# A change to a kernel

A Trainium2 kernel in raw Bass. Each change is traced through the code before it is run; then its result is given, and at the end why.

## The inputs

The reference program's inputs, by name, type and shape:

~~~text
x: float32 [1354, 128]
adj: int32 [1354, 1354]
L0_gnn_W: float32 [128, 128]
L0_gnn_a: float32 [256, 1]
L0_ffn_Wg: float32 [128, 8]
L0_ffn_bg: float32 [8]
L0_ffn_bias: float32 [8]
L0_ffn_W1: float32 [8, 128, 256]
L0_ffn_b1: float32 [8, 256]
L0_ffn_W2: float32 [8, 256, 128]
L0_ffn_b2: float32 [8, 128]
L1_gnn_W0: float32 [128, 128]
L1_gnn_W1: float32 [128, 128]
L1_gnn_a1: float32 [256, 1]
L1_gnn_W2: float32 [128, 128]
L1_gnn_a2: float32 [256, 1]
L1_gnn_W3: float32 [128, 128]
L1_gnn_a3: float32 [256, 1]
L1_ffn_router_w1: float32 [128, 64]
L1_ffn_router_b1: float32 [64]
L1_ffn_router_w2: float32 [64, 6]
L1_ffn_router_b2: float32 [6]
L1_ffn_expert_w1: float32 [6, 128, 128]
L1_ffn_expert_b1: float32 [6, 128]
L1_ffn_expert_w2: float32 [6, 128, 128]
L1_ffn_expert_b2: float32 [6, 128]
L1_ffn_expert_w3: float32 [6, 128, 128]
L1_ffn_expert_b3: float32 [6, 128]
L2_gnn_W: float32 [128, 128]
L2_gnn_a: float32 [64, 1]
L2_gnn_gamma: float32 [128]
L2_gnn_beta: float32 [128]
L2_ffn_weight: float32 [128, 128]
L2_ffn_bias: float32 [128]
L3_gnn_W: float32 [128, 128]
L3_gnn_a: float32 [256, 1]
L3_ffn_gate_w: float32 [128, 16]
L3_ffn_gate_b: float32 [16]
L3_ffn_w1: float32 [16, 128, 256]
L3_ffn_w2: float32 [16, 128, 256]
L3_ffn_w3: float32 [16, 256, 128]
~~~

## The kernel

This version passes the check below. Parts that the changes do not touch are left out, as marked.

~~~python
from contextlib import ExitStack
import concourse.bass as bass
from concourse import mybir
F32 = mybir.dt.float32
F32R = mybir.dt.float32r
BF16 = mybir.dt.bfloat16
I32 = mybir.dt.int32
U32 = mybir.dt.uint32
ALU = mybir.AluOpType
ACT = mybir.ActivationFunctionType
AX_X = mybir.AxisListType.X
P = 128
D = 128
LN_EPS = 1e-5
BANK = 512
AW = D + 2
SLOTS = 3
GATS = [("G0", 0.2), ("G1a", 0.01), ("G1b", 0.01), ("G1c", 0.01), ("G2", None), ("G3", 0.2)]
# ... lines 19 to 25 stand in the diff
    NT = -(-N // P)
    NP = NT * P
    LAST = N - (NT - 1) * P
    CHUNKS = [(c, min(BANK, NP - c)) for c in range(0, NP, BANK)]
    NCH = len(CHUNKS)
    GROUPS = [(b, b * SLOTS, min(SLOTS, NT - b * SLOTS)) for b in range(-(-NT // SLOTS))]
    NG = len(GROUPS)
    TPB = BANK // P
    assert NT % 2 == 1 and LAST < P
    EXPERTS_BEFORE = [sum(e for e, _ in MOES[:f]) for f in range(len(MOES))]
    with ExitStack() as ctx:
        def sb(name, shape, dt=F32):
            return ctx.enter_context(nc.sbuf_tensor(name, shape, dt))
        def sem(name):
            return ctx.enter_context(nc.semaphore(name))
        x = sb("x", [P, NT, D])
        xn = sb("xn", [P, NT, D])
        inT = sb("inT", [P, NP])
        maskT = sb("maskT", [P, NT, NP], BF16)
        mask_nat = [sb(f"mask_nat{b}", [P, NP], BF16) for b in range(2)]
# ... lines 46 to 57 left out
        w_ext = sb("w_ext", [P, len(GATS), D + 1])
        a_row = [[sb(f"a_row{g}_{h}", [P, D]) for h in range(2)] for g in range(len(GATS))]
        wa = sb("wa", [P, len(GATS), 2])
        wa_rep = [[sb(f"wa_rep{g}_{h}", [P, P]) for h in range(2)] for g in range(len(GATS))]
        dot_junk = sb("dot_junk", [P, D])
        w0 = sb("w0", [P, D])
        wh = sb("wh", [P, NT, AW])
# ... lines 65 to 68 left out
        f1_pos = sb("f1_pos", [P, NP])
        low = [sb(f"low{b}", [P, NP]) for b in range(2)]
        prob = [sb(f"prob{b}", [P, NP]) for b in range(2)]
        adj_i = [buf[:, 0:N].bitcast(I32) for buf in low]
        count_junk = f1_pos[:, 0:NP // 2].bitcast(BF16)[:, 0:N]
        inv_sum = sb("inv_sum", [P, NT])
        hp = sb("hp", [P, NT, D])
        hp_exp = sb("hp_exp", [P, NT, D])
        gate_w = [sb("gate_w0", [P, 8]), sb("gate_w1", [64, 6]), sb("gate_w2", [P, 16])]
        gate_b = [sb(f"gate_b{f}", [P, e]) for f, (e, _) in enumerate(MOES)]
# ... lines 79 to 81 left out
        router_h = sb("router_h", [64, NP])
# ... lines 83 to 86 left out
        top_at = sb("top_at", [P, NT, 8], U32)
        top_at_f = sb("top_at_f", [P, NT, 8])
        top_w = sb("top_w", [P, NT, 4])
        disp = sb("disp", [P, NT, 16])
        disp_2 = sb("disp_2", [P, NT, 16])
# ... lines 92 to 107 stand in the diff
        gamma = sb("gamma", [P, D])
        beta = sb("beta", [P, D])
        ps = ctx.enter_context(nc.psum_tensor("ps", [P, 8, BANK], F32))
        TILE_BANKS, ROW_BANKS, MISC = 0, 4, 7
        def tiles_in(bank, n, width):
            return ps[:, bank, 0:n * width].rearrange("p (s w) -> p s w", w=width)
        def row_bank(c):
            return ps[:, ROW_BANKS + c, 0:CHUNKS[c][1]]
        def tile_out(t):
            return ps[:, t // TPB, (t % TPB) * P:(t % TPB + 1) * P]
        def cols(t):
            return slice(t * P, (t + 1) * P)
        x_in = sem("x_in")
# ... lines 121 to 126 stand in the diff
        dve_done = sem("dve_done")
        act_done = sem("act_done")
        pad_cleared = sem("pad_cleared")
        adj_used = sem("adj_used")
        mask_made = sem("mask_made")
        degree_made = sem("degree_made")
        mask_turned = sem("mask_turned")
        mask_copied = sem("mask_copied")
# ... lines 135 to 139 left out
        inT_made = sem("inT_made")
# ... lines 141 to 150 left out
        prob_made = sem("prob_made")
        prob_used = sem("prob_used")
        att_made = sem("att_made")
# ... lines 154 to 162 left out
        disp_turned = sem("disp_turned")
        dispT_made = sem("dispT_made")
        bias_made = sem("bias_made")
        bias_added = sem("bias_added")
# ... lines 167 to 178 stand in the diff
        y_made = sem("y_made")
        y_used = sem("y_used")
        expert_used = sem("expert_used")
        lin_made = sem("lin_made")
        INPUTS = {name: i for i, name in enumerate(
            ["G0", "F0", "G1n", "G1a", "G1b", "G1c", "F1", "G2", "F2", "G3", "F3"])}
        TOKENS = {name: i for i, name in enumerate(
            ["G0", "F0", "G1n", "G1b", "G1c", "F1", "G2", "F2", "G3", "F3"])}
# ... lines 187 to 189 left out
        def row(name, lo, hi):
            ap = io[name]
            flat = ap.rearrange("a b -> (a b)") if len(ap.shape) == 2 else ap
            return flat[lo:hi].rearrange("(o n) -> o n", o=1).to_broadcast([P, hi - lo])
        param_loads = []
        for g, (w, a) in enumerate(GAT_PARAMS):
            param_loads.append((w_ext[:, g, 0:D], io[w]))
            if a:
                param_loads.append((a_row[g][0][:], row(a, 0, D)))
                param_loads.append((a_row[g][1][:], row(a, D, 2 * D)))
        param_loads += [
            (w0[:], io["L1_gnn_W0"]),
            (gate_w[0][:], io["L0_ffn_Wg"]), (gate_w[1][:], io["L1_ffn_router_w2"]),
            (gate_w[2][:], io["L3_ffn_gate_w"]),
            (gate_b[0][:], row("L0_ffn_bg", 0, 8)), (gate_b_more[:], row("L0_ffn_bias", 0, 8)),
            (gate_b[1][:], row("L1_ffn_router_b2", 0, 6)), (gate_b[2][:], row("L3_ffn_gate_b", 0, 16)),
            (router_w1[:], io["L1_ffn_router_w1"]),
            (router_b1[:], io["L1_ffn_router_b1"].rearrange("(p o) -> p o", o=1)),
            (bias_out[0][:], io["L0_ffn_b2"]), (bias_out[1][:], io["L1_ffn_expert_b3"]),
            (lin_wT[:], io["L2_ffn_weight"]), (lin_b[:], row("L2_ffn_bias", 0, D)),
            (gamma[:], row("L2_gnn_gamma", 0, D)), (beta[:], row("L2_gnn_beta", 0, D)),
        ]
# ... lines 212 to 233 stand in the diff
            sp.dma_start(x[:, 0:NT - 1, :], io["x"][0:(NT - 1) * P, :].rearrange("(t p) d -> p t d", p=P)).then_inc(x_in, 16)
            sp.wait_ge(pad_cleared, 1)
            sp.dma_start(x[0:LAST, NT - 1, :], io["x"][(NT - 1) * P:N, :]).then_inc(x_in, 16)
            for t in range(NT):
                rows = P if t < NT - 1 else LAST
                if t >= 2:
                    sp.wait_ge(adj_used, t - 1)
                if t == NT - 1:
# ... lines 242 to 256 stand in the diff
            sp.wait_ge(y_used, sum(e for e, _ in MOES))
            sp.dma_start(io["out"][0:(NT - 1) * P, :].rearrange("(t p) d -> p t d", p=P), x[:, 0:NT - 1, :]).then_inc(out_stored, 16)
            sp.dma_start(io["out"][(NT - 1) * P:N, :], x[0:LAST, NT - 1, :]).then_inc(out_stored, 16)
            sp.wait_ge(out_stored, 32)
        @block.gpsimd
        def _(pool):
# ... lines 263 to 274 left out
            pool.affine_select(out=ident[:], in_=ident[:], compare_op=ALU.not_equal, fill=1.0, base=0,
                               pattern=[[-1, P]], channel_multiplier=1)
            pool.affine_select(out=ident_h[:], in_=ident_h[:], compare_op=ALU.not_equal, fill=1.0, base=0,
                               pattern=[[-1, P]], channel_multiplier=1)
            pool.affine_select(out=real[:], in_=real[:], compare_op=ALU.is_gt, fill=0.0, base=N,
                               pattern=[[-P, NT]], channel_multiplier=-1)
            pool.affine_select(out=count[:], in_=count[:], compare_op=ALU.not_equal, fill=float(N), base=-N,
                               pattern=[[P, NT]], channel_multiplier=1)
            pool.iota(iota_e[:], pattern=[[1, 16]], base=0, channel_multiplier=0,
                      allow_small_or_imprecise_dtypes=True).then_inc(consts_made, 1)
            for dst, src in param_loads:
                pool.dma_start(dst, src).then_inc(params_in, 16)
            def rsqrt(n):
                pool.wait_ge(var_made, n)
                pool.tensor_tensor(rstd[:], var_eps[:], minus_half[:], ALU.pow).then_inc(rstd_made, 1)
# ... lines 290 to 309 stand in the diff
                rsqrt(n)
                if stage in ("F0", "F1", "F3"):
                    mixture(("F0", "F1", "F3").index(stage))
        @block.tensor
        def _(pe):
            def turn_masks():
                for t in range(NT):
                    half = 2 * (t % 2)
                    pe.wait_ge(mask_made, t + 1)
                    if t >= 2:
                        pe.wait_ge(mask_copied, t - 1)
                    out = ps[:, half:half + 2, :].rearrange("p b n -> p (b n)").bitcast(BF16)
                    for j in range(NT):
                        m = pe.transpose(out[:, cols(j)], mask_nat[t % 2][:, cols(j)], ident_h[:])
                    m.then_inc(mask_turned, 1)
            def rows_from_tiles(tiles):
                for c, (c0, w) in enumerate(CHUNKS):
                    for t in range(c0 // P, (c0 + w) // P):
                        m = pe.transpose(ps[:, ROW_BANKS + c, (t % TPB) * P:(t % TPB + 1) * P], tiles[:, t, :], ident[:])
# ... lines 329 to 332 left out
            def wait_input(name):
                pe.wait_ge(inT_made, NCH * (INPUTS[name] + 1))
            def attention(g):
                name, alpha = GATS[g]
                wait_input(name)
                a = SCORED.index(g) if alpha is not None else None
                if alpha is not None:
                    for c, (c0, w) in enumerate(CHUNKS):
                        w = min(w, N - c0)
                        m = pe.matmul(ps[:, ROW_BANKS + c, 0:w], wa_rep[g][1][:], inT[:, c0:c0 + w], start=True, stop=True)
                    m.then_inc(f2_made, 1)
                pe.wait_ge(sum_made, g + 1)
                for b, t0, n in GROUPS:
                    for t in range(t0, t0 + n):
                        m = pe.matmul(ps[:, b, (t - t0) * AW:(t - t0) * AW + D + 1], inT[:, cols(t)], w_ext[:, g, :],
                                      start=True, stop=True)
                    m.then_inc(wh_made, 1)
                if alpha is not None:
                    pe.wait_ge(f2_max_made, a + 1)
                    for c, (c0, w) in enumerate(CHUNKS):
                        m = pe.matmul(row_bank(c), wa_rep[g][0][:], inT[:, c0:c0 + w], start=True, stop=True)
# ... lines 354 to 373 stand in the diff
                    neighbours(2 * k + 2, 0)
                neighbours(NT - 2, 1)
                neighbours(NT - 1, 0, last=True)
            def mixture(f):
                E, kind = MOES[f]
                base = EXPERTS_BEFORE[f]
                wait_input(f"F{[0, 1, 3][f]}")
                if kind == "relu2":
                    for c, (c0, w) in enumerate(CHUNKS):
                        m = pe.matmul(ps[0:64, ROW_BANKS + c, 0:w], router_w1[:], inT[:, c0:c0 + w], start=True, stop=True)
                    m.then_inc(router_rows, 1)
                    pe.wait_ge(router_h_made, 1)
                src = router_h if kind == "relu2" else inT
# ... lines 387 to 396 stand in the diff
                def units(e, b, which, first=False):
                    if 0 in which:
                        pe.wait_ge(in_w_split, base + e + 1)
                    for u in which:
                        half, c = divmod(u, NCH)
                        c0, w = CHUNKS[c]
                        if not (first and u < ring):
                            pe.wait_ge(hid_made, UNITS * (base + e) + u - ring + 1)
# ... lines 405 to 421 stand in the diff
                        pe.wait_ge(bias_added, f + 1)
                    halves = (1,) if kind == "relu2" else (0, 1)
# ... lines 424 to 441 stand in the diff
                    for c, (c0, w) in enumerate(CHUNKS):
                        for t in range(c0 // P, (c0 + w) // P):
                            m = pe.transpose(ps[0:E, c, (t % TPB) * P:(t % TPB + 1) * P], disp[:, t, 0:E], ident[:])
                    m.then_inc(disp_turned, 1)
                    pe.wait_ge(dispT_made, f + 1)
# ... lines 447 to 463 stand in the diff
            pe.wait_ge(weights_made, 1)
            pe.wait_ge(mask_copied, NT)
            attention(0)
            normed_rows("F0")
# ... lines 468 to 470 left out
            for c, (c0, w) in enumerate(CHUNKS):
                pe.matmul(row_bank(c), w0[:], inT[:, c0:c0 + w], start=True, stop=True).then_inc(rows_made, 1)
            attention(1)
            for g, name in ((2, "G1b"), (3, "G1c")):
                pe.wait_ge(xn_made, TOKENS[name] + 1)
                rows_from_tiles(hp)
                attention(g)
            normed_rows("F1")
# ... lines 479 to 483 left out
            for t in range(NT):
                m = pe.matmul(tile_out(t), inT[:, cols(t)], lin_wT[:], start=True, stop=True)
# ... lines 486 to 488 left out
            normed_rows("F3")
            mixture(2)
        @block.scalar
        def _(act):
            chain = 0
            def copy_rows(name):
                for c, (c0, w) in enumerate(CHUNKS):
                    act.wait_ge(rows_made, NCH * INPUTS[name] + c + 1)
                    act.activation(inT[:, c0:c0 + w], row_bank(c), ACT.Copy).then_inc(inT_made, 1)
            def attention(g):
                _, alpha = GATS[g]
                for b, t0, n in GROUPS:
                    act.wait_ge(wh_made, NG * g + b + 1)
                    act.activation(wh[:, t0:t0 + n, 0:D + 1], tiles_in(b, n, AW)[:, :, 0:D + 1], ACT.Copy).then_inc(wh_copied, 1)
                if alpha is not None:
                    a = SCORED.index(g)
                    act.wait_ge(f2_shifted, a + 1)
# ... lines 506 to 512 stand in the diff
                    lower(0, 0, first=True)
                    lower(1, 1, first=True)
                    with act.Fori(1, (NT - 1) // 2) as k:
                        lower(2 * k, 0)
                        lower(2 * k + 1, 1)
                    lower(NT - 1, 0)
                    for b, t0, n in GROUPS:
                        act.wait_ge(hp_made, NG * a + b + 1)
                        act.activation(hp_exp[:, t0:t0 + n, :], hp[:, t0:t0 + n, :], ACT.Exp).then_inc(hp_exp_made, 1)
            def mixture(f):
                E, kind = MOES[f]
                base = EXPERTS_BEFORE[f]
                exps = [0, 1, 3][f]
                if kind == "relu2":
                    act.wait_ge(router_rows, 1)
                    rows = ps[0:64, ROW_BANKS:ROW_BANKS + NCH, :].rearrange("p b n -> p (b n)")[:, 0:NP]
                    act.activation(router_h[:], rows, ACT.Relu, bias=router_b1[:]).then_inc(router_h_made, 1)
                    act.wait_ge(top_diff_made, exps + 1)
                    act.activation(route_exp[:, :, 0:E], logits[:, :, 0:E], ACT.Exp)
                    act.activation(top_w[:, :, 1], top_w[:, :, 0], ACT.Exp).then_inc(top_exp_made, 1)
                    exps += 1
                act.wait_ge(top_diff_made, exps + 1)
                act.activation(top_w[:, :, 1], top_w[:, :, 0], ACT.Exp).then_inc(top_exp_made, 1)
                def high_in(e, b, k, first=False):
# ... lines 537 to 556 stand in the diff
                        c0, w = CHUNKS[c]
                        act.wait_ge(unit_made, UNITS * (base + e) + u + 1)
                        if kind == "silu":
                            s = u % 2
# ... lines 561 to 581 stand in the diff
                    act.wait_ge(disp_turned, f + 1)
                    rows = ps[0:E, 0:NCH, :].rearrange("p b n -> p (b n)")[:, 0:NP]
                    act.activation(dispT[0:E, :], rows, ACT.Copy).then_inc(dispT_made, 1)
                units(1, 1, 0, first=True)
                with act.Fori(1, E // 2 - 1) as k:
                    units(2 * k, 0, k)
                    units(2 * k + 1, 1, k)
                units(E - 2, 0, E // 2 - 1)
                units(E - 1, 1, E // 2 - 1, last=True)
            copy_rows("G0")
            for t in range(NT):
# ... lines 593 to 595 left out
                act.activation(count_junk, mask_nat[t % 2][:, 0:N], ACT.Copy, accum_out=degree[:, t:t + 1]).then_inc(degree_made, 1)
            attention(0)
            copy_rows("F0")
# ... lines 599 to 606 left out
            copy_rows("F1")
# ... lines 608 to 613 left out
            copy_rows("F3")
            mixture(2)
        @block.vector
        def _(dve):
# ... lines 618 to 628 left out
            def normalise(src, dst):
                nonlocal norms
                norms += 1
                for t in range(NT):
                    ins = dve.bn_stats(stats[:, t, :], src[:, t, :])
# ... lines 634 to 639 left out
                for t in range(NT):
                    ins = dve.tensor_scalar(dst[:, t, :], src[:, t, :], moments[:, t, 0:1], rstd[:, t:t + 1],
                                            ALU.subtract, ALU.mult)
                return ins
            def attention(g):
                name, alpha = GATS[g]
                a = SCORED.index(g) if alpha is not None else None
                dve.wait_ge(inT_made, NCH * (INPUTS[name] + 1))
                dve.reduce_sum(inT[:, N:N + 1], inT[:, 0:N], AX_X).then_inc(sum_made, 1)
# ... lines 649 to 657 stand in the diff
                    dve.wait_ge(f2_max_made, a + 1)
                    dve.wait_ge(wh_copied, NG * (g + 1))
                    link(dve.scalar_tensor_tensor(f2_shift[:], wh[:, :, D], f2_max[:], real[:], ALU.subtract, ALU.mult))
                    dve.tensor_scalar(f2_alpha[:], f2_shift[:], alpha, None, ALU.mult).then_inc(f2_shifted, 1)
                    dve.wait_ge(f1_made, a + 1)
                    dve.tensor_scalar(f1_pos[:], rows[:, 0:NP], f2_max[:], 0.0, ALU.add, ALU.max).then_inc(f1_read, 1)
# ... lines 664 to 684 stand in the diff
                    link(dve.reciprocal(inv_sum[:, t0:t0 + n], acc[:, :, D + 1]))
                    ins = dve.tensor_tensor(hp[:, t0:t0 + n, :], acc[:, :, 0:D], each(inv_sum[:, t0:t0 + n], D), ALU.mult)
                    if alpha is None:
                        link(ins)
                    else:
                        ins.then_inc(hp_made, 1)
                if alpha is None:
                    return
                for b, t0, n in GROUPS:
                    dve.wait_ge(hp_exp_made, NG * a + b + 1)
                    e = hp_exp[:, t0:t0 + n, :]
                    h = hp[:, t0:t0 + n, :]
                    link(dve.tensor_scalar(e, e, 1.0, -1.0, ALU.min, ALU.add))
                    ins = dve.tensor_tensor(h, h, e, ALU.max)
                    if name not in ("G1a", "G1b"):
                        link(ins)
                        ins = dve.tensor_tensor(x[:, t0:t0 + n, :], x[:, t0:t0 + n, :], h, ALU.add)
                        link(ins)
                if name in ("G1a", "G1b"):
                    ins.then_inc(xn_made, 1)
            def mixture(f):
                E, kind = MOES[f]
                base = EXPERTS_BEFORE[f]
# ... lines 708 to 715 stand in the diff
                                      ALU.subtract).then_inc(in_lo_made, 1)
                dve.wait_ge(logits_made, f + 1)
                if wide > E:
                    dve.memset(logits[:, :, E:wide], -1e30)
                link(dve.tensor_tensor(lg, tiles_in(MISC, NT, E), along_tiles(gate_b[f][:]), ALU.add))
# ... lines 721 to 729 left out
                if kind == "relu2":
                    link(dve.tensor_tensor(lg, lg, each(top[:, :, 0], E), ALU.subtract))
                    dve.tensor_tensor(top_w[:, :, 0], top[:, :, 1], top[:, :, 0], ALU.subtract).then_inc(top_diff_made, 1)
                    exps += 1
                    dve.wait_ge(top_exp_made, exps)
                    link(dve.reduce_sum(route_sum[:], route_exp[:, :, 0:E], AX_X))
                    link(dve.reciprocal(top_w[:, :, 2], route_sum[:]))
                    link(dve.tensor_scalar(top_w[:, :, 1], top_w[:, :, 1], -1.0, None, ALU.add))
                    dve.tensor_tensor(top_w[:, :, 0], top_w[:, :, 1], top_w[:, :, 2], ALU.mult).then_inc(top_diff_made, 1)
                else:
                    dve.tensor_tensor(top_w[:, :, 0], top[:, :, 1], top[:, :, 0], ALU.subtract).then_inc(top_diff_made, 1)
# ... lines 741 to 743 left out
                link(dve.tensor_tensor(top_w[:, :, 3], top_w[:, :, 1], top_w[:, :, 2], ALU.mult))
                places = along_tiles(iota_e[:, 0:E])
                for q, dst in enumerate((disp, disp_2)):
                    link(dve.tensor_tensor(dst[:, :, 0:E], places, each(top_at_f[:, :, q], E), ALU.is_equal))
# ... lines 748 to 774 stand in the diff
                    for c, (c0, w) in enumerate(CHUNKS):
                        if c < NCH - 1:
                            dve.wait_ge(y_made, (NCH - 1) * (base + e) + c + 1)
                        else:
                            dve.wait_ge(expert_used, base + e + 1)
                        for t in range(c0 // P, (c0 + w) // P):
# ... lines 781 to 800 stand in the diff
                    step(2 * k + 1, 1)
                combine(E - 1)
                dve.wait_ge(y_used, base + E)
            def token_input(src=None):
# ... lines 805 to 818 left out
            def copy_out(t):
                dve.wait_ge(mask_turned, t + 1)
                half = 2 * (t % 2)
                src = ps[:, half:half + 2, :].rearrange("p b n -> p (b n)").bitcast(BF16)[:, 0:NP]
                dve.tensor_copy(maskT[:, :, cols(t)], src.rearrange("p (j n) -> p j n", n=P)).then_inc(mask_copied, 1)
# ... lines 824 to 835 left out
            dve.tensor_copy(wh[:, :, D + 1], count[:])
            for g in SCORED:
                for h in range(2):
                    dst = wa[:, g, h:h + 1]
                    link(dve.tensor_tensor_reduce(dot_junk[:], w_ext[:, g, 0:D], a_row[g][h][:], 1.0, 0.0,
                                                  ALU.mult, ALU.add, dst))
                    dve.tensor_scalar(wa_rep[g][h][:], ones[:], dst, None, ALU.mult)
            link(dve.memset(w_ext[:, :, D], 0.0))
            for g in SCORED:
                ins = dve.tensor_copy(w_ext[:, g, D:D + 1], wa[:, g, 1:2])
# ... lines 846 to 857 left out
            link(normalise(hp, hp_exp))
            link(dve.tensor_tensor(hp_exp[:], hp_exp[:], along_tiles(gamma[:]), ALU.mult))
            link(dve.tensor_tensor(hp_exp[:], hp_exp[:], along_tiles(beta[:]), ALU.add))
            link(dve.tensor_tensor(x[:], x[:], hp_exp[:], ALU.add))
            token_input()
            dve.wait_ge(lin_made, 1)
            lin_out = ps[:, 0:NCH, :].rearrange("p b n -> p (b n)")[:, 0:NP].rearrange("p (t d) -> p t d", d=D)
            link(dve.tensor_tensor(hp_exp[:], lin_out, along_tiles(lin_b[:]), ALU.add))
            link(dve.tensor_tensor(x[:], x[:], hp_exp[:], ALU.add))
# ... lines 867 to 871 left out
def kernel(**inputs):
# ... lines 873 to 876 left out
    arrays, io = {}, {}
    for name, value in inputs.items():
# ... lines 879 to 883 left out
        if name == "L0_ffn_b1":
            a = a.reshape(a.shape[0], 2, P).transpose(0, 2, 1)
        elif name == "L1_ffn_expert_b1":
            name, a = "L1_ffn_expert_b12", np.stack([a, np.asarray(inputs["L1_ffn_expert_b2"])], axis=-1)
        elif name == "L2_ffn_weight":
# ... lines 889 to 891 left out
        io[name] = nc.dram_tensor(f"in_{name}", a.shape, mybir.dt.from_np(a.dtype), kind="ExternalInput").ap()
    io["out"] = nc.dram_tensor("out", inputs["x"].shape, F32, kind="ExternalOutput").ap()
    build(nc, io)
    result = run_bass_kernel_spmd(nc, [arrays], core_ids=[0])
    return result.results[0]["out"]
~~~

## The check

Each version is built for the chip and then run in the instruction-level simulator with its race detector on. The run must end, and the outputs must be finite and agree with the reference within bounds. A version can fail by a data race, a semaphore race, a deadlock, NaN or inf, wrong values, a read of memory that it has not written, or a refusal by the build. The simulator fills memory that was never written with NaN and refuses most reads of bytes that still belong to an earlier tile. The race detector takes semaphore waits and drains, with what follows from them, as order. Queue order serves between TensorE's matmuls and transposes, except in the row-tile case below; on another engine it does not order a compute instruction's write after an earlier compute instruction's read, whatever the distance. It also counts as data races, when nothing orders them, two engines on one PSUM bank and 32-partition quadrant, reads included; two matmuls from different row tiles of one tiling mode into one bank and quadrant; and two Pool instructions in which different Q7 cores both read or both write the same 16 partitions, the cores being counted from each operand's start partition. A wait on an engine's compute instruction covers its earlier compute instructions. Most reads of SBUF or PSUM bytes last written under another tensor's name are refused, padding included.

## Change 1, to the kernel above

~~~diff
--- before.py
+++ after.py
@@ -19,7 +19,8 @@
 SCORED = [g for g, (_, alpha) in enumerate(GATS) if alpha is not None]
 MOES = [(8, "relu"), (6, "relu2"), (16, "silu")]
 BIAS_AT = 768
-HID_RING = 4
+OUT_AT, OUT_END = [256, 256, 512], [512, 384, 768]
+SPLIT = [256, 128, 512]
 UNITS = 6
 def build(nc, io):
     N = io["x"].shape[0]
@@ -92,16 +93,14 @@
         dispT = sb("dispT", [8, NP])
         bias_out = [sb("bias_out0", [8, D]), sb("bias_out1", [6, D])]
         w_exp = [sb(f"w_exp{b}", [P, BIAS_AT + 2]) for b in range(2)]
-        w_hi = [sb(f"w_hi{b}", [P, BIAS_AT], F32R) for b in range(2)]
-        w_lo = [sb(f"w_lo{b}", [P, BIAS_AT], F32R) for b in range(2)]
+        w_hi = [sb(f"w_hi{b}", [P, max(SPLIT)], F32R) for b in range(2)]
+        w_lo = [sb(f"w_lo{b}", [P, max(SPLIT)], F32R) for b in range(2)]
         in_hi = sb("in_hi", [P, NP], F32R)
         in_lo = sb("in_lo", [P, NP], F32R)
-        hid_f = [buf[:, :, :].rearrange("p t d -> p (t d)")[:, i * BANK:(i + 1) * BANK] for buf in (hp, hp_exp) for i in range(2)]
-        hid_hi = [sb(f"hid_hi{b}", [P, 2, NP], F32R) for b in range(2)]
-        hid_lo = [sb(f"hid_lo{b}", [P, 2, NP], F32R) for b in range(2)]
-        mask_r = [in_hi, in_lo]
-        wh_hi, wh_lo = [buf[:, :, :].rearrange("p h n -> p (h n)")[:, 0:NT * AW].rearrange("p (t w) -> p t w", w=AW)
-                        for buf in (hid_hi[0], hid_lo[0])]
+        hid = [sb(f"hid{b}", [P, 2, NP]) for b in range(2)]
+        wh_part = [hid[0][:, h, :].bitcast(BF16)[:, 0:NT * AW].rearrange("p (t w) -> p t w", w=AW) for h in range(2)] + [
+            hid[1][:, 0, :].bitcast(BF16)[:, 0:NT * AW].rearrange("p (t w) -> p t w", w=AW)]
+        wh_rest = sb("wh_rest", [P, NT, AW])
         silu = [f1_pos[:, b * BANK:(b + 1) * BANK] for b in range(2)]
         lin_wT = sb("lin_wT", [P, D])
         lin_b = sb("lin_b", [P, D])
@@ -121,6 +120,7 @@
         adj_in = [sem(f"adj_in{b}") for b in range(2)]
         params_in = sem("params_in")
         experts_in = [sem(f"experts_in{b}") for b in range(2)]
+        experts_out_in = [sem(f"experts_out_in{b}") for b in range(2)]
         out_stored = sem("out_stored")
         pool_made = sem("pool_made")
         consts_made = sem("consts_made")
@@ -167,12 +167,8 @@
         unit_made = sem("unit_made")
         silu_made = sem("silu_made")
         hid_made = sem("hid_made")
-        hid_hi_made = sem("hid_hi_made")
-        hid_lo_made = sem("hid_lo_made")
         in_w_split = sem("in_w_split")
-        out_w_split = sem("out_w_split")
         in_w_high = sem("in_w_high")
-        out_w_high = sem("out_w_high")
         in_hi_made = sem("in_hi_made")
         in_lo_made = sem("in_lo_made")
         wh_split = sem("wh_split")
@@ -212,22 +208,23 @@
         PARAMS = 16 * len(param_loads)
         X_LOADS = 32
         def expert_loads(f, e, b):
+            def one(name):
+                return io[name][bass.ds(e, 1)].rearrange("e p n -> (e p) n")
+            biases = w_exp[b][:, BIAS_AT:BIAS_AT + 2]
             if f == 0:
-                return [(w_exp[b][:, 0:256], io["L0_ffn_W1"][bass.ds(e, 1)].rearrange("e p n -> (e p) n")),
-                        (w_exp[b][:, 256:512].rearrange("p (c n) -> p c n", c=2),
-                         io["L0_ffn_W2"][bass.ds(e, 1)].rearrange("e (c p) n -> (e p) c n", c=2)),
-                        (w_exp[b][:, BIAS_AT:BIAS_AT + 2], io["L0_ffn_b1"][bass.ds(e, 1)].rearrange("e p n -> (e p) n"))]
+                return [(w_exp[b][:, 0:256], one("L0_ffn_W1")), (biases, one("L0_ffn_b1"))]
             if f == 1:
-                return [(w_exp[b][:, i * P:(i + 1) * P],
-                         io[f"L1_ffn_expert_w{i + 1}"][bass.ds(e, 1)].rearrange("e p n -> (e p) n")) for i in range(3)] + [
-                    (w_exp[b][:, BIAS_AT:BIAS_AT + 2], io["L1_ffn_expert_b12"][bass.ds(e, 1)].rearrange("e p n -> (e p) n"))]
-            return [(w_exp[b][:, 0:256], io["L3_ffn_w1"][bass.ds(e, 1)].rearrange("e p n -> (e p) n")),
-                    (w_exp[b][:, 256:512], io["L3_ffn_w2"][bass.ds(e, 1)].rearrange("e p n -> (e p) n")),
-                    (w_exp[b][:, 512:768].rearrange("p (c n) -> p c n", c=2),
-                     io["L3_ffn_w3"][bass.ds(e, 1)].rearrange("e (c p) n -> (e p) c n", c=2))]
-        LOADS = [3, 4, 3]
-        OUT_AT, OUT_END = [256, 256, 512], [512, 384, 768]
+                return [(w_exp[b][:, i * P:(i + 1) * P], one(f"L1_ffn_expert_w{i + 1}")) for i in range(2)] + [
+                    (biases, one("L1_ffn_expert_b12"))]
+            return [(w_exp[b][:, 0:256], one("L3_ffn_w1")), (w_exp[b][:, 256:512], one("L3_ffn_w2"))]
+        def output_load(f, e, b):
+            src = io[["L0_ffn_W2", "L1_ffn_expert_w3", "L3_ffn_w3"][f]][bass.ds(e, 1)]
+            n = OUT_END[f] - OUT_AT[f]
+            return (w_exp[b][:, OUT_AT[f]:OUT_END[f]].rearrange("p (c n) -> p c n", n=D),
+                    src.rearrange("e (c p) n -> (e p) c n", c=n // D))
+        LOADS = [2, 3, 2]
         LOADED_BEFORE = [sum(16 * LOADS[q] * (MOES[q][0] // 2) for q in range(f)) for f in range(len(MOES))]
+        OUT_LOADED_BEFORE = [16 * EXPERTS_BEFORE[f] // 2 for f in range(len(MOES))]
         block = ctx.enter_context(nc.Block())
         @block.sync
         def _(sp):
@@ -242,15 +239,16 @@
                     sp.wait_ge(pad_cleared, 2)
                 sp.dma_start(adj_i[t % 2][0:rows, :], io["adj"][t * P:t * P + rows, :]).then_inc(adj_in[t % 2], 16)
             for f, (E, _) in enumerate(MOES):
-                def load(e, b):
-                    sp.wait_ge(out_w_split, EXPERTS_BEFORE[f] + e - 1)
+                def load(e, b, first=False):
+                    if not first or f > 0:
+                        sp.wait_ge(hid_made, UNITS * (EXPERTS_BEFORE[f] + e - 1))
                     for dst, src in expert_loads(f, e, b):
                         sp.dma_start(dst, src).then_inc(experts_in[b], 16)
+                    if not first or f > 0:
+                        sp.wait_ge(expert_used, EXPERTS_BEFORE[f] + e - 1)
+                    sp.dma_start(*output_load(f, e, b)).then_inc(experts_out_in[b], 16)
                 for b in range(2):
-                    if f > 0:
-                        sp.wait_ge(out_w_split, EXPERTS_BEFORE[f] + b - 1)
-                    for dst, src in expert_loads(f, b, b):
-                        sp.dma_start(dst, src).then_inc(experts_in[b], 16)
+                    load(b, b, first=True)
                 with sp.Fori(1, E // 2) as k:
                     for b in range(2):
                         load(2 * k + b, b)
@@ -290,20 +288,13 @@
             def mixture(f):
                 E, kind = MOES[f]
                 base = EXPERTS_BEFORE[f]
-                def low_halves(e, b, lo, hi, high, done):
-                    pool.wait_ge(high, base + e + 1)
-                    pool.tensor_tensor(w_lo[b][:, lo:hi], w_exp[b][:, lo:hi], w_hi[b][:, lo:hi].bitcast(F32),
-                                       ALU.subtract).then_inc(done, 1)
-                def step(e, b, last=False):
-                    if not last:
-                        low_halves(e + 1, 1 - b, 0, OUT_AT[f], in_w_high, in_w_split)
-                    low_halves(e, b, OUT_AT[f], OUT_END[f], out_w_high, out_w_split)
-                low_halves(0, 0, 0, OUT_AT[f], in_w_high, in_w_split)
-                with pool.Fori(0, E // 2 - 1) as k:
-                    step(2 * k, 0)
-                    step(2 * k + 1, 1)
-                step(E - 2, 0)
-                step(E - 1, 1, last=True)
+                def low_halves(e, b):
+                    pool.wait_ge(in_w_high, base + e + 1)
+                    pool.tensor_tensor(w_lo[b][:, 0:SPLIT[f]], w_exp[b][:, 0:SPLIT[f]],
+                                       w_hi[b][:, 0:SPLIT[f]].bitcast(F32), ALU.subtract).then_inc(in_w_split, 1)
+                with pool.Fori(0, E // 2) as k:
+                    low_halves(2 * k, 0)
+                    low_halves(2 * k + 1, 1)
             n = 0
             for stage in ("G0", "F0", "G1n", "F1", "G2", "G2 inside", "F2", "G3", "F3"):
                 n += 1
@@ -354,20 +345,28 @@
                     m.then_inc(f1_made, 1)
                 pe.wait_ge(wh_copied, NG * (g + 1))
                 if alpha is None:
-                    pe.wait_ge(wh_split, 2)
+                    pe.wait_ge(wh_split, 5)
+                    pe.wait_ge(mask_copied, NT)
                 def neighbours(j, b, first=False, last=False):
-                    pe.wait_ge(prob_made, NT * g + 1 + j)
-                    pairs = ((prob, wh),) if alpha is not None else ((mask_r, wh_hi), (mask_r, wh_lo))
+                    if alpha is not None:
+                        pe.wait_ge(prob_made, NT * a + 1 + j)
+                        left = prob[b]
+                        rights = [wh[:, bass.ds(j, 1), :].rearrange("p o n -> p (o n)")]
+                    else:
+                        left = maskT[:, bass.ds(j, 1), :].rearrange("p o n -> p (o n)")
+                        rights = [part[:, bass.ds(j, 1), :].rearrange("p o n -> p (o n)") for part in wh_part]
                     for bank, t0, n in GROUPS:
                         for t in range(t0, t0 + n):
-                            for q, (left, right) in enumerate(pairs):
-                                m = pe.matmul(ps[:, bank, (t - t0) * AW:(t - t0 + 1) * AW], left[b][:, cols(t)],
-                                              right[:, bass.ds(j, 1), :].rearrange("p o n -> p (o n)"),
-                                              start=first and t == t0 and q == 0, stop=last and q == len(pairs) - 1,
+                            for q, right in enumerate(rights):
+                                m = pe.matmul(ps[:, bank, (t - t0) * AW:(t - t0 + 1) * AW], left[:, cols(t)], right,
+                                              start=first and t == t0 and q == 0, stop=last and q == len(rights) - 1,
                                               skip_group_check=True)
                         if last and bank < NG - 1:
                             m.then_inc(att_made, 1)
-                    m.then_inc(att_made if last else prob_used, 1)
+                    if last:
+                        m.then_inc(att_made, 1)
+                    elif alpha is not None:
+                        m.then_inc(prob_used, 1)
                 neighbours(0, 0, first=True)
                 with pe.Fori(0, (NT - 3) // 2) as k:
                     neighbours(2 * k + 1, 1)
@@ -387,10 +386,10 @@
                 for t in range(NT):
                     m = pe.matmul(ps[:, MISC, t * E:(t + 1) * E], src[:, cols(t)], gate_w[f][:], start=True, stop=True)
                 m.then_inc(logits_made, 1)
-                def product(out, left, right, first=True, last=True):
-                    pe.matmul(out, left[0], right[0], start=first, stop=False)
+                def product(out, left, right):
+                    pe.matmul(out, left[0], right[0], start=True, stop=False)
                     pe.matmul(out, left[0], right[1], start=False, stop=False)
-                    return pe.matmul(out, left[1], right[0], start=False, stop=last)
+                    return pe.matmul(out, left[1], right[0], start=False, stop=True)
                 def w_cols(b, lo):
                     return w_hi[b][:, lo:lo + P], w_lo[b][:, lo:lo + P]
                 ring = 2 if kind == "silu" else 4
@@ -405,17 +404,18 @@
                         s = (UNITS * b + u) % ring
                         x_halves = in_hi[:, c0:c0 + w], in_lo[:, c0:c0 + w]
                         if kind == "relu2" and half == 1:
-                            pe.wait_ge(hid_lo_made, UNITS * (base + e) + c + 1)
-                            x_halves = hid_hi[b][:, 0, c0:c0 + w], hid_lo[b][:, 0, c0:c0 + w]
-                        if kind == "silu":
+                            pe.wait_ge(hid_made, UNITS * (base + e) + c + 1)
+                            m = pe.matmul(ps[:, 3 + s, 0:w], w_exp[b][:, P:2 * P], hid[b][:, 0, c0:c0 + w],
+                                          start=True, stop=True)
+                        elif kind == "silu":
                             product(ps[:, 3 + 2 * s, 0:w], w_cols(b, half * P), x_halves)
                             m = product(ps[:, 4 + 2 * s, 0:w], w_cols(b, 256 + half * P), x_halves)
                         else:
                             m = product(ps[:, 3 + s, 0:w], w_cols(b, half * P), x_halves)
                         m.then_inc(unit_made, 1)
-                def output(e, b, first=False):
-                    pe.wait_ge(hid_lo_made, UNITS * (base + e + 1))
-                    pe.wait_ge(out_w_split, base + e + 1)
+                def output(e, b, k, first=False):
+                    pe.wait_ge(hid_made, UNITS * (base + e + 1))
+                    pe.wait_ge(experts_out_in[b], OUT_LOADED_BEFORE[f] + 16 * (k + 1))
                     if not first:
                         pe.wait_ge(y_used, base + e)
                     elif f < 2:
@@ -424,18 +424,18 @@
                     for c, (c0, w) in enumerate(CHUNKS):
                         for t in range(c0 // P, (c0 + w) // P):
                             for q, half in enumerate(halves):
-                                m = product(tile_out(t), (hid_hi[b][:, half, cols(t)], hid_lo[b][:, half, cols(t)]),
-                                            w_cols(b, OUT_AT[f] + q * P), first=q == 0, last=q == len(halves) - 1)
+                                m = pe.matmul(tile_out(t), hid[b][:, half, cols(t)],
+                                              w_exp[b][:, OUT_AT[f] + q * P:OUT_AT[f] + (q + 1) * P],
+                                              start=q == 0, stop=q == len(halves) - 1)
                         m.then_inc(y_made if c < NCH - 1 else expert_used, 1)
-                def step(e, b):
+                def step(e, b, k, first=False):
                     if kind == "relu2":
                         units(e, b, range(0, NCH))
-                        output(e - 1, 1 - b)
+                        output(e - 1, 1 - b, k + b - 1, first)
                         units(e, b, range(NCH, UNITS))
                     else:
                         units(e, b, range(UNITS))
-                        output(e - 1, 1 - b)
-                pe.wait_ge(in_lo_made, NCH * (f + 1))
+                        output(e - 1, 1 - b, k + b - 1, first)
                 units(0, 0, range(UNITS), first=True)
                 if f < 2:
                     pe.wait_ge(disp_made, f + 1)
@@ -447,17 +447,11 @@
                     for t in range(NT):
                         m = pe.matmul(tile_out(t), dispT[0:E, cols(t)], bias_out[f][:], start=True, stop=True)
                     m.then_inc(bias_made, 1)
-                if kind == "relu2":
-                    units(1, 1, range(0, NCH))
-                    output(0, 0, first=True)
-                    units(1, 1, range(NCH, UNITS))
-                else:
-                    units(1, 1, range(UNITS))
-                    output(0, 0, first=True)
+                step(1, 1, 0, first=True)
                 with pe.Fori(1, E // 2) as k:
-                    step(2 * k, 0)
-                    step(2 * k + 1, 1)
-                output(E - 1, 1)
+                    step(2 * k, 0, k)
+                    step(2 * k + 1, 1, k)
+                output(E - 1, 1, E // 2 - 1)
             pe.wait_ge(consts_made, 1)
             normed_rows("G0")
             turn_masks()
@@ -506,7 +500,7 @@
                     act.activation(f2_exp[:], f2_shift[:], ACT.Exp).then_inc(f2_exp_made, 1)
                     def lower(j, b, first=False):
                         if not first:
-                            act.wait_ge(prob_made, NT * g + j - 1)
+                            act.wait_ge(prob_made, NT * a + j - 1)
                         act.wait_ge(f1_read, a + 1)
                         act.activation(low[b][:], f1_pos[:], ACT.Exp, bias=f2_alpha[:, bass.ds(j, 1)],
                                        scale=alpha - 1.0).then_inc(low_made, 1)
@@ -537,20 +531,9 @@
                     act.wait_ge(experts_in[b], LOADED_BEFORE[f] + 16 * LOADS[f] * (k + 1))
                     if not first or f > 0:
                         act.wait_ge(unit_made, UNITS * (base + e - 1))
-                    act.activation(w_hi[b][:, 0:OUT_AT[f]], w_exp[b][:, 0:OUT_AT[f]], ACT.Copy).then_inc(in_w_high, 1)
-                def high_out(e, b, first=False):
-                    if not first or f > 0:
-                        act.wait_ge(expert_used, base + e - 1)
-                    out = slice(OUT_AT[f], OUT_END[f])
-                    act.activation(w_hi[b][:, out], w_exp[b][:, out], ACT.Copy).then_inc(out_w_high, 1)
-                def hidden_high(e, b, u):
-                    half, c = divmod(u, NCH)
-                    c0, w = CHUNKS[c]
-                    act.wait_ge(hid_made, UNITS * (base + e) + u + 1)
-                    act.activation(hid_hi[b][:, half, c0:c0 + w], hid_f[(UNITS * b + u) % HID_RING][:, 0:w],
-                                   ACT.Copy).then_inc(hid_hi_made, 1)
+                    act.activation(w_hi[b][:, 0:SPLIT[f]], w_exp[b][:, 0:SPLIT[f]], ACT.Copy).then_inc(in_w_high, 1)
                 def units(e, b, k, first=False, last=False):
-                    if not first or f > 0:
+                    if kind != "silu" and (not first or f > 0):
                         act.wait_ge(expert_used, base + e - 1)
                     for u in range(UNITS):
                         half, c = divmod(u, NCH)
@@ -561,21 +544,13 @@
                             if not first or b or u >= 2:
                                 act.wait_ge(hid_made, UNITS * (base + e) + u - 1)
                             act.activation(silu[s][:, 0:w], ps[:, 3 + 2 * s, 0:w], ACT.Silu).then_inc(silu_made, 1)
-                            if u:
-                                hidden_high(e, b, u - 1)
                         else:
-                            s = (UNITS * b + u) % HID_RING
-                            if not (first and b == 0 and u < HID_RING):
-                                act.wait_ge(hid_lo_made, UNITS * (base + e) + u - HID_RING + 1)
+                            s = (UNITS * b + u) % 4
                             bias = w_exp[b][:, BIAS_AT + half:BIAS_AT + half + 1]
-                            act.activation(hid_hi[b][:, half, c0:c0 + w], ps[:, 3 + s, 0:w], ACT.Relu,
-                                           bias=bias).then_inc(hid_hi_made, 1)
-                            act.activation(hid_f[s][:, 0:w], ps[:, 3 + s, 0:w], ACT.Relu, bias=bias).then_inc(hid_made, 1)
+                            act.activation(hid[b][:, half, c0:c0 + w], ps[:, 3 + s, 0:w], ACT.Relu,
+                                           bias=bias).then_inc(hid_made, 1)
                         if u == NCH - 1 and not last:
                             high_in(e + 1, 1 - b, k + b, first and b == 0)
-                    if kind == "silu":
-                        hidden_high(e, b, UNITS - 1)
-                    high_out(e, b, first)
                 high_in(0, 0, 0, first=True)
                 units(0, 0, 0, first=True)
                 if f < 2:
@@ -649,9 +624,14 @@
                 rows = ps[:, ROW_BANKS:ROW_BANKS + NCH, :].rearrange("p b n -> p (b n)")
                 if alpha is None:
                     dve.wait_ge(wh_copied, NG * (g + 1))
-                    dve.tensor_copy(wh_hi, wh[:]).then_inc(wh_split, 1)
-                    dve.wait_ge(wh_split, 1)
-                    dve.tensor_tensor(wh_lo, wh[:], wh_hi.bitcast(F32), ALU.subtract).then_inc(wh_split, 1)
+                    rest = wh[:]
+                    for q in range(3):
+                        dve.tensor_copy(wh_part[q], rest).then_inc(wh_split, 1)
+                        if q < 2:
+                            dve.wait_ge(wh_split, 2 * q + 1)
+                            dve.tensor_tensor(wh_rest[:], rest, wh_part[q], ALU.subtract).then_inc(wh_split, 1)
+                            dve.wait_ge(wh_split, 2 * q + 2)
+                            rest = wh_rest[:]
                 if alpha is not None:
                     dve.wait_ge(f2_made, a + 1)
                     dve.tensor_reduce(f2_max[:], rows[:, 0:N], AX_X, ALU.max).then_inc(f2_max_made, 1)
@@ -664,21 +644,18 @@
                     dve.wait_ge(f2_exp_made, a + 1)
                 def weights(j, b, first=False):
                     if not first:
-                        dve.wait_ge(prob_used, (NT - 1) * g + j - 1)
+                        dve.wait_ge(prob_used, (NT - 1) * a + j - 1)
                     mask = maskT[:, bass.ds(j, 1), :].rearrange("p o n -> p (o n)")
-                    if alpha is None:
-                        dve.wait_ge(mask_copied, NT)
-                        dve.tensor_copy(mask_r[b][:], mask).then_inc(prob_made, 1)
-                        return
                     dve.wait_ge(low_made, NT * a + j + 1)
                     dve.scalar_tensor_tensor(prob[b][:], low[b][:], f2_exp[:, bass.ds(j, 1)], mask,
                                              ALU.max, ALU.mult).then_inc(prob_made, 1)
-                weights(0, 0, first=True)
-                weights(1, 1, first=True)
-                with dve.Fori(1, (NT - 1) // 2) as k:
-                    weights(2 * k, 0)
-                    weights(2 * k + 1, 1)
-                weights(NT - 1, 0)
+                if alpha is not None:
+                    weights(0, 0, first=True)
+                    weights(1, 1, first=True)
+                    with dve.Fori(1, (NT - 1) // 2) as k:
+                        weights(2 * k, 0)
+                        weights(2 * k + 1, 1)
+                    weights(NT - 1, 0)
                 for b, t0, n in GROUPS:
                     dve.wait_ge(att_made, NG * g + b + 1)
                     acc = tiles_in(b, n, AW)
@@ -708,8 +685,8 @@
                 exps = [0, 1, 3][f]
                 lg = logits[:, :, 0:E]
                 wide = max(E, 8)
-                dve.wait_ge(inT_made, NCH * (INPUTS[("F0", "F1", "F3")[f]] + 1))
                 for c, (c0, w) in enumerate(CHUNKS):
+                    dve.wait_ge(inT_made, NCH * INPUTS[("F0", "F1", "F3")[f]] + c + 1)
                     dve.tensor_copy(in_hi[:, c0:c0 + w], inT[:, c0:c0 + w]).then_inc(in_hi_made, 1)
                     dve.wait_ge(in_hi_made, NCH * f + c + 1)
                     dve.tensor_tensor(in_lo[:, c0:c0 + w], inT[:, c0:c0 + w], in_hi[:, c0:c0 + w].bitcast(F32),
@@ -748,27 +725,13 @@
                     link(dve.tensor_tensor(dst[:, :, 0:E], dst[:, :, 0:E], each(top_w[:, :, 2 + q], E), ALU.mult))
                 dve.tensor_tensor(disp[:, :, 0:E], disp[:, :, 0:E], disp_2[:, :, 0:E], ALU.add).then_inc(disp_made, 1)
                 dve.wait_ge(disp_made, f + 1)
-                def low_half(e, b, u):
-                    half, c = divmod(u, NCH)
-                    c0, w = CHUNKS[c]
-                    dve.wait_ge(hid_hi_made if kind == "silu" else hid_made, UNITS * (base + e) + u + 1)
-                    dve.tensor_tensor(hid_lo[b][:, half, c0:c0 + w], hid_f[(UNITS * b + u) % HID_RING][:, 0:w],
-                                      hid_hi[b][:, half, c0:c0 + w].bitcast(F32), ALU.subtract).then_inc(hid_lo_made, 1)
-                def units(e, b, which, first=False):
-                    for u in which:
-                        if kind == "silu":
-                            c0, w = CHUNKS[u % NCH]
-                            if not (first and b == 0 and u < HID_RING):
-                                dve.wait_ge(hid_lo_made, UNITS * (base + e) + u - HID_RING + 1)
-                            dve.wait_ge(silu_made, UNITS * e + u + 1)
-                            dve.tensor_tensor(hid_f[(UNITS * b + u) % HID_RING][:, 0:w], silu[u % 2][:, 0:w],
-                                              ps[:, 4 + 2 * (u % 2), 0:w], ALU.mult).then_inc(hid_made, 1)
-                            if u:
-                                low_half(e, b, u - 1)
-                        else:
-                            low_half(e, b, u)
-                    if kind == "silu":
-                        low_half(e, b, UNITS - 1)
+                def units(e, b):
+                    for u in range(UNITS if kind == "silu" else 0):
+                        half, c = divmod(u, NCH)
+                        c0, w = CHUNKS[c]
+                        dve.wait_ge(silu_made, UNITS * e + u + 1)
+                        dve.tensor_tensor(hid[b][:, half, c0:c0 + w], silu[u % 2][:, 0:w],
+                                          ps[:, 4 + 2 * (u % 2), 0:w], ALU.mult).then_inc(hid_made, 1)
                 def combine(e, first=False):
                     if not first:
                         dve.wait_ge(y_used, base + e)
@@ -781,20 +744,15 @@
                             ins = dve.scalar_tensor_tensor(x[:, t, :], tile_out(t), disp[:, t, bass.ds(e, 1)], x[:, t, :],
                                                            ALU.mult, ALU.add)
                     ins.then_inc(y_used, 1)
-                units(0, 0, range(UNITS), first=True)
+                units(0, 0)
                 if f < 2:
                     dve.wait_ge(bias_made, f + 1)
                     dve.tensor_tensor(x[:], x[:], ps[:, 0:NCH, :].rearrange("p b n -> p (b n)")[:, 0:NP]
                                       .rearrange("p (t d) -> p t d", d=D), ALU.add).then_inc(bias_added, 1)
                     dve.wait_ge(bias_added, f + 1)
                 def step(e, b, first=False):
-                    if kind == "relu2":
-                        units(e, b, range(NCH))
-                        combine(e - 1, first)
-                        units(e, b, range(NCH, UNITS))
-                    else:
-                        units(e, b, range(UNITS))
-                        combine(e - 1, first)
+                    units(e, b)
+                    combine(e - 1, first)
                 step(1, 1, first=True)
                 with dve.Fori(1, E // 2) as k:
                     step(2 * k, 0)
~~~

### Trace

1. Hunks in order.
 - Constants: `HID_RING` goes; `OUT_AT`, `OUT_END` move up; `SPLIT = [256, 128, 512]`.
 - Buffers: `w_hi`/`w_lo` shrink to 512 columns; `hid[b]` fp32 replaces `hid_f`, `hid_hi`, `hid_lo`; `wh_part` lies in `hid` as BF16; new `wh_rest`.
 - Semaphores: `experts_out_in[b]` arrives; `hid_hi_made`, `hid_lo_made`, `out_w_split`, `out_w_high` go.
 - Loads: the output weights' DMAs move to `output_load`, apart from the input weights' loads, `LOADS = [2, 3, 2]`.
 - SP: inputs wait on `hid_made`, outputs on `expert_used`.
 - Pool: only input weights are split.
 - PE: G2 uses `maskT` with three BF16 parts; `output` is a plain fp32 product; the `in_lo_made` wait goes.
 - ACT: the high copies of outputs and hidden units go; `prob_made` counts by `a`.
 - DVE: three-way split of `wh`, no `weights` for G2, no low halves, `in_hi` per chunk.

2. Sizes. `UNITS = 6` with `divmod(u, NCH)` gives NCH = 3, so NT is 9 or 11. A `wh_part` needs NT·130 BF16 and has 2·NT·128 per half. It fits. SBUF shrinks: four `[P, 2, NP]` buffers become two, and `wh_rest` adds 520·NT bytes. No sum is needed.

3. The split of `wh`. Copy part 0 → `wh_split` 1, wait 1, subtract → 2, wait 2, copy part 1 → 3, wait 3, in-place subtract → 4, wait 4, copy part 2 → 5. PE waits for 5. Each DVE read or overwrite of `wh_rest` has a wait in front. The bytes are read under the name `hid`, which also wrote them. BF16 against BF16 in the matmul is a matched pair, and three parts keep about 24 bits.

4. G2 counters. `prob_made` now totals NT per scored g, and waits use NT·a: for G3, a = 4, so the first is 4·NT+1. `prob_used` uses (NT-1)·a in the same way. `att_made` still gets NG per g, G2 included through `if last`. The counts agree.

5. Does PE read `in_lo` too early without its wait? PE's first unit waits `in_w_split` ≥ base+1; Pool waits `in_w_high`; ACT's `high_in(0, 0, 0)` comes after `act.wait_ge(top_diff_made, exps + 1)`, which DVE raises after the `in_lo` subtractions. A wait on DVE's instruction covers its earlier ones, so the chain holds.

6. Weight splits. ACT's `high_in(e)` waits `unit_made` ≥ 6(base+e-1), so units of e-2 have read `w_hi[b]` and `w_lo[b]`. Pool writes `w_lo` after `in_w_high`. `experts_in` for f=1, e=2, b=0: LOADED_BEFORE = 16·2·4 = 128, plus 48·2. SP has sent 128 + 96 by then. For relu2, PE reads `w_exp[b][:, P:2 * P]` directly; the same chain through `in_w_split` carries that DMA's completion.

7. Output weights. `output(0,0,0)` waits OUT_LOADED_BEFORE+16; the step for 2k calls `output(2k-1, 1, k-1)` and that for 2k+1 calls `output(2k, 0, k)`. The last is `output(E-1, 1, E/2-1)`. OUT_LOADED_BEFORE = [0, 64, 112] per parity, matching 8/2 and 14/2 loads. Sound.

8. Reuse of `hid`. For relu kinds ACT waits `expert_used` ≥ base+e-1. For silu, DVE writes `hid[b]` of e after `combine(e-2)`, whose last chunk waited `expert_used` ≥ base+e-1. G2's parts are written after F1's last combine, and F3 starts after the `att_made` waits. No overlap.

9. Reuse of `w_exp` inside one mixture. The input load for e waits `hid_made` ≥ 6(base+e-1): every unit of e-2 is finished, hence PE's, Pool's and ACT's reads of its input weights and biases. The output columns 256:512, 256:384 or 512:768 are left alone by that load and get their own wait on `expert_used`. Within one f the two regions are disjoint, so this is ordered.

10. Across mixtures, are the regions still disjoint? f=0 → f=1: inputs of f=1 go to 0:256 and 768:770, outputs of f=0 sat in 256:512. Disjoint. f=1 → f=2: outputs of f=1 sat in 256:384, while f=2 loads `(w_exp[b][:, 256:512], one("L3_ffn_w2"))` as an input. These overlap in 256:384.

11. What orders that load? For f=2, e=0, b=0, base = 14: SP waits `hid_made` ≥ 6·13 = 78, so global experts 0..12 have their hidden units. Expert 12 is f=1, e=4, b=0. Its reader is `output(4, 0, 2)`, which waits `hid_made` ≥ 6·(8+4+1) = 78, the very same value, and comes after three units of expert 13. It then reads `w_exp[0][:, 256:384]`.

12. Could an earlier SP wait cover it? SP's previous wait is in `load(5, 1)` of f=1: `expert_used` ≥ 8+5-1 = 12, which covers outputs of experts 0..11 only. The wait `expert_used` ≥ 13 stands after the input DMAs of f=2, e=0. ACT's 78th `hid_made` comes through `unit_made` of expert 12, whose PE instruction precedes `output(4)`. Nothing orders the DMA write after the PE reads.

13. Parity 1 repeats it: f=2, e=1 waits `hid_made` ≥ 84, and `output(5, 1, 2)` of f=1 waits for 84 too before it reads `w_exp[1][:, 256:384]`; SP has only `expert_used` ≥ 13 behind it. The old `out_w_split` wait covered the output columns' readers of that time; the new wait covers only input readers.

14. Remaining places. `in_hi` per chunk waits NCH·INPUTS+c+1 for just the chunk read, and earlier PE reads are covered by the previous mixture's `y_used`. PSUM banks 3..6 for units are released by `hid_made`. For silu, that DVE increment follows `silu_made`, so both banks of the pair are free.

15. Weighing. One fault stands: SP's L3 w2 DMA into `w_exp[b][:, 256:512]` against PE's last L1 output matmuls on 256:384. It is unordered on every schedule, so a race detector should report it near the end of F1. Stale or mixed weights would be a later consequence. The forecast is a data race.

Verdict before the run: it fails with a data race (chance of passing: 4 in 100).

### Result

The version failed with a data race.

~~~text
RaceCondition: Single-core race (core 0)
WRITE(w_exp0) without proper synchronization with prior op READ(w_exp0) which is PE instruction #1251, but this WRITE is only synchronized with PE instructions through #1235. The current op is SDMA packets on HWDGE queue of SP (qSPDynamicHW) engines 0,1,2,3,4,5,6,7,8,9,10,11,12,13,14,15 (#62 on engine 0).
Prior Instruction I-1492 :  PE Matmult out=[dt.float32@ps_set+768:[[4096, 128], [1, 128]]] in=[dt.float32@w_exp0_set+256:[[770, 128], [1, 128]], dt.float32@hid0_set+2176:[[2816, 128], [1, 128]]] start_tensor_calc=True stop_tensor_calc=True tile_size=(128, 128) tile_position=(0, 0) 
Current Instruction I-186 :  SP DMACopy out=[dt.float32@w_exp0_set+256:[[770, 128], [1, 256]]] in=[dt.float32@in_L3_ffn_w2_set:[[256, 128], [1, 256]]] queue=qSPDynamicHW mode=Copy oob_is_err=True cce_op=AluOpType.bypass single_packet=False ant_dge_precooked=True  update:S[experts_in0]+=16
~~~

## Trying a fix

Steps 10 to 12 found it: #1251 is output tile 6 of expert 12, sixteen PE instructions past #1235 (nine products, seven tiles); I-186 fills w_exp0 from 256. SP must wait for expert_used before a mixture's first input loads; later inputs miss the output columns.

~~~diff
--- before.py
+++ after.py
@@ -243,4 +243,6 @@
                     if not first or f > 0:
                         sp.wait_ge(hid_made, UNITS * (EXPERTS_BEFORE[f] + e - 1))
+                    if first and f > 0:
+                        sp.wait_ge(expert_used, EXPERTS_BEFORE[f] + e - 1)
                     for dst, src in expert_loads(f, e, b):
                         sp.dma_start(dst, src).then_inc(experts_in[b], 16)
~~~

For f=2 the new waits are expert_used ≥ 13 and ≥ 14, which cover the last L1 output reads of w_exp[0] and w_exp[1] before the L3 inputs land. No F1 output needs an F3 load, so no cycle of waits arises. The risk left is a fault that this race hid, in G2's dynamic maskT operand, its three-part sum or F3; the counts there agree, so a pass is likely. Chance of passing: 88 in 100.

The patched version passed the check.

The pass bears out the cause; the version was not run on a chip. The patch cures the fault but orders more than needed: only f=2's first `L3_ffn_w2` loads, into 256:512, need the new waits. L1's inputs, 0:256 and 768:770, miss L0's outputs in 256:512, and `L3_ffn_w1`, into 0:256, misses L1's outputs in 256:384, so the overlap of those loads with the last outputs is given up. The "nine products" are nine matmuls of three `product` calls. The waits of 14 and of f=1 were not tested alone.

## Why change 1 failed

The check asks that a DMA write be ordered by semaphore waits or drains, with what follows from them, after earlier compute instructions' reads of its bytes. Before the change PE read `w_hi` and `w_lo`, not `w_exp`, and SP's wait on `out_w_split` came after ACT's and Pool's reads of the output columns.

A chip is exposed too. The Trainium skill's page on DMA says the engines do not wait on semaphores; the issuing sequencer does so before dispatch. Nothing else holds this write back. Whether a chip would give wrong values was not tried.

The trace in hindsight. Steps 10 to 12 decided it, and the message confirms their pair for `w_exp0`. The parity 1 case of step 13 is not named by the message; the patched version's wait of 14 covers it, and that race was not run separately. The patched version's pass settles, for the simulator, the split of `wh`, the dropped `in_lo_made` wait and the counters of steps 3 to 8. The message's partition step 2816 = 2·1408 fixes NT at 11, which step 2 left as 9 or 11.

To carry over. When a buffer's load is split into regions, each guarded by its own readers' semaphore, check the regions again across phases whose layouts differ: the first loads of a new phase can overwrite columns that the old phase used for the other region and guarded with the other semaphore.
